# A change to a kernel

A Trainium2 kernel in raw Bass. Each change is traced through the code before it is run; then its result is given, and at the end why.

## The inputs

From the reference program:

~~~python
kernel_name = 'mk_metaformer_d1_conv_nchw128_348d61'
_drawn_inputs = setup_inputs
def setup_inputs(seed: int = 0):
    np.random.seed(seed)
    _w = jnp.asarray
    def _rec_inputs():
        import jax
        import jax.numpy as jnp
        _gk = jax.random.key(seed)
        x = -0.000125 + 0.9999 * jax.random.normal(jax.random.fold_in(_gk, 1), (16, 128, 128, 128), jnp.float32)
        return x
    x = _rec_inputs()
    def _L0_conv_setup():
        import jax, jax.numpy as jnp
        import numpy as np
        HEADS = 4
        DIM_HEAD = 32
        DIM = 128
        HIDDEN = HEADS * DIM_HEAD
        key = jax.random.key(seed)
        k1, k2, k3, k4 = jax.random.split(key, 4)
        b, c, h, w = (16, DIM, 128, 128)
        x = jax.random.normal(k1, (b, c, h, w), dtype=jnp.float32)
        w_qkv = jax.random.normal(k2, (HIDDEN * 3, DIM), dtype=jnp.float32) * (1.0 / np.sqrt(DIM))
        w_out = jax.random.normal(k3, (DIM, HIDDEN), dtype=jnp.float32) * (1.0 / np.sqrt(HIDDEN))
        b_out = jax.random.normal(k4, (DIM,), dtype=jnp.float32) * 0.01
        g = jnp.ones((DIM,), dtype=jnp.float32)
        return {'x': x, 'w_qkv': w_qkv, 'w_out': w_out, 'b_out': b_out, 'g': g}
    _L0_conv_all = _L0_conv_setup()
    _L0_conv_in = {k: v for k, v in _L0_conv_all.items() if k in ('w_qkv', 'w_out', 'b_out', 'g', )}
    del _L0_conv_all
    def _L0_ffn_setup():
        import jax, jax.numpy as jnp
        import numpy as np
        BN_EPS = 1e-05
        key = jax.random.key(seed)
        k1, k2, k3 = jax.random.split(key, 3)
        B, T, I, H = (64, 2048, 128, 128)
        x = jax.random.normal(k1, (B, T, I), dtype=jnp.float32)
        W = jax.random.normal(k2, (H, I), dtype=jnp.float32) * (1.0 / np.sqrt(I))
        V = jnp.linalg.qr(jax.random.normal(k3, (H, H), dtype=jnp.float32))[0]
        gamma = jnp.ones((H,), dtype=jnp.float32)
        beta = jnp.zeros((H,), dtype=jnp.float32)
        return {'x': x, 'W': W, 'V': V, 'gamma': gamma, 'beta': beta}
    _L0_ffn_all = _L0_ffn_setup()
    _L0_ffn_in = {k: v for k, v in _L0_ffn_all.items() if k in ('W', 'V', 'gamma', 'beta', )}
    del _L0_ffn_all
    return {
        "x": x,
        "L0_conv_w_qkv": _L0_conv_in["w_qkv"],
        "L0_conv_w_out": _L0_conv_in["w_out"],
        "L0_conv_b_out": _L0_conv_in["b_out"],
        "L0_conv_g": _L0_conv_in["g"],
        "L0_ffn_W": _L0_ffn_in["W"],
        "L0_ffn_V": _L0_ffn_in["V"],
        "L0_ffn_gamma": _L0_ffn_in["gamma"],
        "L0_ffn_beta": _L0_ffn_in["beta"],
    }
def setup_inputs(seed=0):
    import zlib
    import numpy as np
    out = dict(_drawn_inputs(seed))
    spreads = {'L0_conv_g': (1.0, 0.2), 'L0_ffn_gamma': (1.0, 0.6), 'L0_ffn_beta': (0.0, 0.556)}
    factors = {'L0_conv_w_qkv': 8.0, 'L0_conv_w_out': 8.0}
    for name, (base, spread) in spreads.items():
        noise = np.random.default_rng([zlib.crc32(name.encode()), seed]).standard_normal(out[name].shape)
        drawn = base * np.exp(spread * noise) if base else spread * noise
        out[name] = jnp.asarray(drawn.astype(out[name].dtype))
    for name, factor in factors.items():
        out[name] = (out[name] * factor).astype(out[name].dtype)
    return out
~~~

## The kernel

This version passes the check below. Parts that the changes do not touch are left out, as marked.

~~~python
import numpy as np
import concourse.bass as bass
from concourse import mybir
from contextlib import ExitStack
F32 = mybir.dt.float32
BF16 = mybir.dt.bfloat16
I32 = mybir.dt.int32
ALU = mybir.AluOpType
ACT = mybir.ActivationFunctionType
AX = mybir.AxisListType.X
C = 128
HEADS = 4
DH = C // HEADS
CH = 512
TL = CH // 128
SEG = 1024
SG = 4
ST = CH // SG
T = 64
GS = 4
NG = T // GS
RING = 2
CONTRACT = 1.01
HEAD = 8
def build(nc, x, w_qkv, w_out, b_out, g, W, V, gamma, beta, out):
    B, _, N = x.shape
    NC = N // CH
    J = N // SEG
    NB = SEG // T
    COLS = B * J
    CC = COLS // 2
    XP = 1
    IPM = SEG // ST
    TOK = B * N
    assert J % SG == 0 and IPM % 4 == 0 and ST % T == 0 and SG % XP == 0 and NB % 2 == 0 and CC * GS <= 512
    assert NC > HEAD and NC % 8 == 0 and B % 2 == 0
    x1_s = nc.dram_tensor("x1_scratch", (NB, C, COLS, T), F32).ap()
    r_s = nc.dram_tensor("r_scratch", (3, NB, XP, T, COLS // XP), BF16).ap()
    x_v = x.rearrange("b c (m s n) -> b c m s n", s=SG, n=SEG)
    with ExitStack() as ctx:
        def sem(name):
            return ctx.enter_context(nc.semaphore(name))
        def sb(name, shape, dt=F32, stack=ctx):
            return stack.enter_context(nc.sbuf_tensor(name, shape, dt))
        bank = [ctx.enter_context(nc.psum_tensor(f"bank{i}", [C, 512], F32)) for i in range(8)]
        ident = sb("ident", [C, C])
        VT = sb("VT", [C, C])
        WzT = sb("WzT", [C, C])
        zbias = sb("zbias", [C, 1])
        r_all = sb("r_all", [C, TOK // C])
        ones = sb("ones", [64, C], BF16)
        y = [sb(f"y{c}", [C, RING, GS, CC]) for c in range(2)]
        y_start = [sb(f"y_start{c}", [C, CC]) for c in range(2)]
        n_sweeps = sb("n_sweeps", [1, 1], I32)
        w_in, ident_ok = sem("w_in"), sem("ident_ok")
        wT_ps, cert = sem("wT_ps"), sem("cert")
        wT_sb, setup, setup_pool, dve_chain = (sem(s) for s in ("wT_sb", "setup", "setup_pool", "dve_chain"))
        x_in = [sem(f"x_in{i}") for i in range(4)]
        xT_ps, x_bn, x_mv, x_var, x_rstd, x_mr, stat, ln = (
            sem(s) for s in ("xT_ps", "x_bn", "x_mv", "x_var", "x_rstd", "x_mr", "stat", "ln"))
        xh_ps, xh_sb, k_ps, kc_max, k_max, ek_sb, ekT_ps, ekT_sb, g_ps, z_upd, g_upd = (
            sem(s) for s in ("xh_ps", "xh_sb", "k_ps", "kc_max", "k_max", "ek_sb", "ekT_ps", "ekT_sb", "g_ps", "z_upd", "g_upd"))
        q_ps, q_max, q_sub, q_exp, q_tot, q_rec, q_nrm, qh_ps, qh_sb = (
            sem(s) for s in ("q_ps", "q_max", "q_sub", "q_exp", "q_tot", "q_rec", "q_nrm", "qh_ps", "qh_sb"))
        img_init, img_rz, gs_sb, gT_ps, gT_sb, ctx_ps, ctx_sb, m_ps, m_sb = (
            sem(s) for s in ("img_init", "img_rz", "gs_sb", "gT_ps", "gT_sb", "ctx_ps", "ctx_sb", "m_ps", "m_sb"))
        x2_in = [sem(f"x2_in{i}") for i in range(4)]
        q_in = [sem(f"q_in{i}") for i in range(4)]
        o_ps, o_sq, o_sum, o_var, o_rstd, o_nrm, on_ps, x1_sb, x1T_ps, s_bn, s_mv, s_var, s_rstd, gram_ps, s_kept, thT_sb = (
            sem(s) for s in ("o_ps", "o_sq", "o_sum", "o_var", "o_rstd", "o_nrm", "on_ps", "x1_sb", "x1T_ps", "s_bn", "s_mv", "s_var",
                             "s_rstd", "gram_ps", "s_kept", "thT_sb"))
        W_mid = sem("W_mid")
        x1_st = [sem(f"x1_st{i}") for i in range(4)]
        r_perm, r_split, r_st = (sem(s) for s in ("r_perm", "r_split", "r_st"))
        bn_c, bn_ps, bn_var, bn_veps, bn_rstd, bn_w, bn_wps, bn_done = (
            sem(s) for s in ("bn_c", "bn_ps", "bn_var", "bn_veps", "bn_rstd", "bn_w", "bn_wps", "bn_done"))
        settled = {e.engine: sem(f"settled_{n}") for n, e in (("sp", nc.sync), ("pool", nc.gpsimd), ("dve", nc.vector))}
        r_in = [sem(f"r_in{p}") for p in range(2)]
        x1_in = [sem(f"x1_in{p}") for p in range(2)]
        out_st = [sem(f"out_st{p}") for p in range(2)]
        start_ok = [sem(f"start_ok{c}") for c in range(2)]
        r_ps = [sem(f"r_ps{c}") for c in range(2)]
        th_ok = [sem(f"th_ok{c}") for c in range(2)]
        z_done = [sem(f"z_done{c}") for c in range(2)]
        pre_ps = [sem(f"pre_ps{c}") for c in range(2)]
        y_sb = [sem(f"y_sb{c}") for c in range(2)]
        slot_free = [sem(f"slot_free{c}") for c in range(2)]
        a = ExitStack()
        def sa(name, shape, dt=F32):
            return sb(name, shape, dt, a)
        wqkv_in = sa("wqkv_in", [C, 3, C])
        wout_in = sa("wout_in", [C, C])
        W_in = sa("W_in", [C, C])
# ... lines 94 to 97 left out
        WoT = sa("WoT", [C, C])
        bias_rows = sa("bias_rows", [C, C])
        WT = sa("WT", [C, C])
        head_mask = sa("head_mask", [C, C])
        tmp = sa("tmp", [C, C])
        small = sa("small", [C, 16])
        cert_row = sa("cert_row", [1, 4])
        minus_half = sa("minus_half", [C, TL])
        veps = sa("veps", [C, 3, TL])
        zeros = sa("zeros", [C, C + 1])
        rP = sa("rP", [C, IPM, COLS])
        rS = sa("rS", [C, 3, IPM, COLS], BF16)
        cov = sa("cov", [C, C + 1])
        Wz = sa("Wz", [C, C])
        xin = sa("xin", [C, 4, CH])
        bn6 = sa("bn6", [C, TL, 6])
        mv = sa("mv", [C, 2, TL, 2])
        rstd = sa("rstd", [C, 2, TL])
        nmr = sa("nmr", [C, 2, TL])
        mr = sa("mr", [C, TL])
        xhT = sa("xhT", [C, 4, TL, C])
        xh = sa("xh", [C, 2, CH])
        nmax = sa("nmax", [C, 2])
        ncmax = sa("ncmax", [C, 1])
        alpha = sa("alpha", [C, 4])
        zc = sa("zc", [C, 4])
        Z = sa("Z", [C, 1])
        G = sa("G", [C, C])
        Gs = sa("Gs", [C, C])
        GT = sa("GT", [C, C])
        ctxT = sa("ctxT", [C, C])
        MT = sa("MT", [C, C])
        ek = sa("ek", [C, 2, CH])
        ekT = sa("ekT", [C, 2, CH])
        q_mx = sa("q_mx", [C, TL * HEADS])
        qs = sa("qs", [C, 4, CH])
        q_sum = sa("q_sum", [C, TL * HEADS])
        q_inv = sa("q_inv", [C, 2, TL * HEADS])
        qhT = sa("qhT", [C, 2, CH])
        q_image = sa("q_image", [C, N])
        x2in = sa("x2in", [C, 4, CH])
        qin = sa("qin", [C, 4, CH])
        sq = sa("sq", [C, 2, CH])
        ssq = sa("ssq", [C, 2, TL])
        orstd = sa("orstd", [C, 2, TL])
        onT = sa("onT", [C, 2, CH])
        s6 = sa("s6", [C, TL, 6])
        smv = sa("smv", [C, 2, TL, 2])
        srstd = sa("srstd", [C, 2, TL])
        thT = sa("thT", [C, 2, TL, C + 1])
        x1o = sa("x1o", [C, 4, CH])
        gram = bank[0]
        xT_b = [bank[1], bank[2]]
        xh_b, k_b, q_b, tr_b, ekT_b = bank[3], bank[4], bank[5], bank[6], bank[7]
        o_b, on_b = [bank[1], bank[2]], bank[3]
        x1T_b = [bank[4], bank[7]]
        def settle(eng):
            eng.sem_inc(settled[eng.engine], 1)
        class Step:
            def __init__(self, b, s, k=None):
                self.b, self.s, self.k = b, s, k
            def has(self, lag):
                if self.k is None:
                    return 0 <= self.s - lag < NC
                assert self.s >= lag
                return True
            def local(self, lag):
                return self.s - lag if self.k is None else self.k * 4 + (self.s - lag)
            def later_image(self):
                return not (isinstance(self.b, int) and self.b == 0)
            def upto(self, lag):
                return self.b * NC + self.local(lag) + 1
            def slot(self, lag, ring):
                return (self.s - lag) % ring
            def in_slot(self, lag, ring):
                c = (self.s - lag) // ring + 1
                return self.b * (NC // ring) + (c if self.k is None else c + self.k * (4 // ring))
        A1_DEPTH, A2_DEPTH = 4, 5
        EARLY = A2_DEPTH - 1
        def images(eng, a1, mixer, a2):
            def loop(b, step):
                with eng.Fori(0, (NC - HEAD) // 4) as k:
                    for s in range(HEAD, HEAD + 4):
                        step(Step(b, s, k))
# ... lines 182 to 200 left out
        def store_r(eng, half):
            dst = r_s.rearrange("e (i k) x t q -> e k t i (x q)", k=ST // T)
            for e in range(3):
                eng.wait_ge(r_split, e + 1)
                for k in range(half, ST // T, 2):
                    eng.dma_start(dst[e, k], rS[k * T:(k + 1) * T, e]).then_inc(r_st, 16)
# ... lines 207 to 217 left out
        SWEEP = NB * NG
        y0 = [yb[:].rearrange("p (x b j) -> p x b j", x=XP, j=J // XP) for yb in y_start]
        def load_x1(sp, blk, p):
            sp.dma_start(x1_t[p][:], x1_s[bass.ds(blk, 1)].rearrange("o c s t -> (o c) s t")).then_inc(x1_in[p], 16)
        def scan_dma(sp):
            def load_r(blk, p):
                sp.dma_start(r_t[r_rows[p]], r_s[:, bass.ds(blk, 1)].rearrange("e o x t q -> e (o x) t q")).then_inc(r_in[p], 16)
# ... lines 225 to 227 left out
            with sp.Fori(0, sweeps) as w:
                def loads(blk, p, used, stored):
                    if used is not None:
                        for c in range(2):
                            sp.wait_ge(th_ok[c], used)
                            settle(sp)
                    load_r(blk, p)
                    if stored is not None:
                        sp.wait_ge(out_st[p], stored)
                        settle(sp)
                    load_x1(sp, blk, p)
                def store(blk, p):
                    for c in range(2):
                        sp.wait_ge(slot_free[c], w * SWEEP + blk * NG + NG + RING)
                        settle(sp)
                    src = x1_t[p][:].rearrange("c (b j) t -> c b j t", j=J)
                    for b in range(B):
                        sp.dma_start(out_v[bass.ds(blk, 1), :, b].rearrange("o c j t -> (o c) j t"), src[:, b]).then_inc(out_st[p], 16)
                stores = w * (NB // 2)
                loads(0, 0, None, None)
                loads(1, 1, w * SWEEP + NG, None)
                with sp.Fori(0, (NB - 2) // 2) as k:
                    for p in range(2):
# ... lines 251 to 254 left out
                for p in range(2):
                    sp.wait_ge(out_st[p], (stores + NB // 2) * 16 * B)
                    settle(sp)
        def scan_tensor(pe):
            def block_steps(group, p, loaded, start, ahead):
                def r_piece(g, c):
                    q, h = (p, g) if g < NG else (1 - p, g - NG)
                    if h == 0 and c == 0:
                        pe.wait_ge(r_in[q], 16 * (loaded if q == p else loaded + 1 - p))
                    if not isinstance(group, int) or group + g > 0:
                        pe.wait_ge(th_ok[c], group + g)
                    pe.matmul(r_b[c][:, 0:GS * CC], ones[r_rows[q]], r_t[r_rows[q], :, h * GS:(h + 1) * GS, c * (CC // XP):(c + 1) * (CC // XP)]
                              .rearrange("e x u q -> e u x q"), start=True, stop=True).then_inc(r_ps[c], 1)
                def z_piece(g, u, c):
                    if u == 0:
                        pe.wait_ge(th_ok[c], group + g + 1)
                    i = pe.matmul(z_b[c][g % 2][:, u * CC:(u + 1) * CC], WzT[:], th_t[c][:, g % 2, u, :],
                                  start=(u == 0), stop=False, skip_group_check=True)
                    if u == GS - 1:
                        i.then_inc(z_done[c], 1)
# ... lines 275 to 305 left out
            with pe.Fori(0, sweeps) as w:
# ... lines 307 to 309 left out
                with pe.Fori(0, NB // 2 - 1) as k:
                    for i in range(2):
                        block_steps(first + (2 * k + 1 + i) * NG, 1 - i, half + k + 2, None, True)
                block_steps(first + (NB - 1) * NG, 1, half + NB // 2 + 1, None, False)
        def scan_scalar(act):
            def block_steps(group, used):
                for g in range(NG):
                    for u in range(GS):
                        for c in range(2):
                            act.wait_ge(pre_ps[c], (group + g) * GS + u + 1)
                            if u == 0 and used is not None:
                                act.wait_ge(slot_free[c], used + g + 1)
                            act.activation(y[c][:, g % RING, u, :], z_b[c][g % 2][:, u * CC:(u + 1) * CC], ACT.Sigmoid,
                                           bias=zbias[:]).then_inc(y_sb[c], 1)
            act.wait_ge(bn_done, 1)
            block_steps(0, None)
            sweeps = act.value_load(n_sweeps[0:1, 0:1], min_val=1, max_val=J)
            with act.Fori(0, sweeps) as w:
                with act.Fori(0, NB) as k:
                    block_steps(w * SWEEP + k * NG + NG, w * SWEEP + k * NG)
        def scan_vector(dve):
            def block_steps(group, p, loaded, first, ahead):
                def scale(g, c):
                    q, h = (p, g) if g < NG else (1 - p, g - NG)
                    if h == 0 and c == 0:
                        dve.wait_ge(x1_in[q], 16 * (loaded if q == p else loaded + 1 - p))
                    dve.wait_ge(r_ps[c], group + g + 1)
                    if not isinstance(group, int) or group + g > 1:
                        dve.wait_ge(z_done[c], group + g - 1)
                    dve.tensor_tensor(th_t[c][:, g % 2].rearrange("p u (x q) -> p u x q", x=XP),
                                      x1_t[q][:, c * CC:(c + 1) * CC, h * GS:(h + 1) * GS].rearrange("p (q x) u -> p u x q", x=XP),
                                      r_b[c][:, 0:GS * CC].rearrange("p (u x q) -> p u x q", u=GS, x=XP),
                                      ALU.mult).then_inc(th_ok[c], 1)
                if first:
                    for g in range(2):
                        for c in range(2):
                            scale(g, c)
                for g in range(NG):
                    if g + 2 < NG or ahead and g == NG - 1:
                        for c in range(2):
                            scale(min(g + 2, NG), c)
                if ahead:
                    for c in range(2):
                        scale(NG + 1, c)
            for c in range(2):
                dve.memset(y_start[c][:], 0.0).then_inc(start_ok[c], 1)
# ... lines 356 to 372 left out
        def scan_pool(pool):
            def block_adds(group, p):
                for g in range(NG):
                    for c in range(2):
                        pool.wait_ge(y_sb[c], (group + g + 1) * GS)
                        dst = x1_t[p][:, c * CC:(c + 1) * CC, g * GS:(g + 1) * GS].rearrange("p (q x) u -> p q x u", x=XP)
                        pool.tensor_tensor(dst, dst, y[c][:, g % RING, :, :].rearrange("p u (x q) -> p q x u", x=XP),
                                           ALU.add).then_inc(slot_free[c], 1)
            sweeps = pool.value_load(n_sweeps[0:1, 0:1], min_val=1, max_val=J)
            with pool.Fori(0, sweeps) as w:
# ... lines 383 to 388 left out
        def _(sp):
            sp.dma_start(wqkv_in[:], w_qkv.rearrange("(a p) c -> p a c", p=C)).then_inc(w_in, 16)
            sp.dma_start(wout_in[:], w_out).then_inc(w_in, 16)
            sp.dma_start(W_in[:], W).then_inc(w_in, 16)
# ... lines 393 to 397 left out
            def chunk(b, m, i):
                n = i % IPM * ST
                return x_v[b, :, bass.ds(m + i // IPM, 1), :, n:n + ST].rearrange("c o s n -> c (o s) n")
            def load_a1(b, m, i):
                sp.dma_start(xin[:, i % 4, :].rearrange("c (s n) -> c s n", n=ST), chunk(b, m, i)).then_inc(x_in[i % 4], 16)
            def load_x2(b, m, i):
                sp.dma_start(x2in[:, i % 4, :].rearrange("c (s n) -> c s n", n=ST), chunk(b, m, i)).then_inc(x2_in[i % 4], 16)
            def load_q(m, i):
                sp.dma_start(qin[:, i % 4, :], q_image[:, bass.ds((IPM * m + i) * CH, CH)]).then_inc(q_in[i % 4], 16)
            def store_x1(b, m, i):
                nb = ST // T
                sp.wait_ge(x1_sb, b * NC + IPM * m + i + 1)
                src = x1o[:, i % 4, :].rearrange("c (s k t) -> c k s t", k=nb, t=T)
                for k in range(nb):
                    sp.dma_start(x1_s[i * nb + k, :, bass.ds(b * J + SG * m, SG), :], src[:, k]).then_inc(x1_st[i % 4], 16)
            def one_image(b, first, last):
                E = NC // IPM
                L = NC // 4
                def turn1(m, i):
                    sp.wait_ge(xT_ps, b * NC + IPM * m + i + 1)
                    load_a1(b, m, i + 4)
                with sp.Fori(0, E - 1) as m:
# ... lines 420 to 425 left out
                if not first:
                    for u in range(4):
                        sp.wait_ge(x1_st[u], b * L * 16 * (ST // T))
                        settle(sp)
                sp.wait_ge(qh_sb, (b + 1) * NC)
                settle(sp)
                for i in range(4):
                    load_q(0, i)
# ... lines 434 to 436 left out
                def turn2(m, i, ahead=True):
                    if ahead:
                        sp.wait_ge(o_ps, b * NC + IPM * m + i + 1)
                        load_q(m, i + 4)
                    store_x1(b, m, i)
                    if ahead:
                        load_x2(b, m, i + 4)
# ... lines 444 to 448 left out
            for i in range(4):
                load_a1(0, 0, i)
            one_image(0, True, B == 1)
            if B > 2:
                with sp.Fori(1, B - 1) as b:
                    one_image(b, False, False)
            one_image(B - 1, False, True)
            for u in range(4):
                sp.wait_ge(x1_st[u], B * NC * 4 * (ST // T))
            sp.wait_ge(gram_ps, B * NC)
            load_x1(sp, NB - 1, 1)
            store_r(sp, 0)
            sp.wait_ge(r_st, 3 * (ST // T) * 16)
            scan_dma(sp)
        @block.tensor
        def _(pe):
            pe.wait_ge(w_in, 8 * 16)
            pe.wait_ge(ident_ok, 1)
            srcs = [wqkv_in[:, 0, :], wqkv_in[:, 1, :], wqkv_in[:, 2, :], wout_in[:]]
            for i, s in enumerate(srcs):
                pe.transpose(bank[1][:, i * C:(i + 1) * C], s, ident[:]).then_inc(wT_ps, 1)
            pe.wait_ge(W_mid, 1)
            for i, s in enumerate([W_in[:], V_in[:]]):
                pe.transpose(bank[2][:, i * C:(i + 1) * C], s, ident[:]).then_inc(wT_ps, 1)
            pe.wait_ge(wT_sb, 6)
            pe.matmul(bank[3][:, 0:C], VT[:], VT[:], start=True, stop=True).then_inc(wT_ps, 1)
            pe.wait_ge(cert, 1)
            pe.transpose(bank[3][0:1, C:2 * C], small[:, 0:1], ident[:]).then_inc(wT_ps, 1)
            pe.matmul(gram[:, 0:C + 1], zeros[:, 0:C], zeros[:], start=True, stop=False, skip_group_check=True)
            pe.wait_ge(setup, 1)
            def step(S):
                if S.has(0):
                    pe.wait_ge(x_in[S.slot(0, 4)], 16 * S.in_slot(0, 4))
                    if S.has(2):
                        pe.wait_ge(ln, S.upto(2))
                    elif S.later_image():
                        pe.wait_ge(o_nrm, S.b * NC)
                    for t in range(TL):
                        i = pe.transpose(xT_b[S.slot(0, 2)][:, t * C:(t + 1) * C], xin[:, S.slot(0, 4), t * C:(t + 1) * C], ident[:])
                    i.then_inc(xT_ps, 1)
                if S.has(2):
                    pe.wait_ge(xh_sb, S.upto(2))
                    if S.has(3):
                        pe.wait_ge(ek_sb, S.upto(3))
                    elif S.later_image():
                        pe.wait_ge(thT_sb, S.b * NC - 1)
                    pe.matmul(k_b[:], WkT[:], xh[:, S.slot(2, 2), :], start=True, stop=True).then_inc(k_ps, 1)
                if S.has(4):
                    pe.wait_ge(q_nrm, S.upto(4))
                    pe.wait_ge(g_upd, S.upto(4))
                    for t in range(TL):
                        i = pe.transpose(tr_b[:, t * C:(t + 1) * C], qhT[:, S.slot(4, 2), t * C:(t + 1) * C], ident[:])
                    i.then_inc(qh_ps, 1)
                if S.has(2):
                    if S.has(3):
                        pe.wait_ge(q_sub, S.upto(3))
                    for t in range(TL):
                        i = pe.matmul(q_b[:, t * C:(t + 1) * C], xh[:, S.slot(2, 2), t * C:(t + 1) * C], WqT[:], start=True, stop=True)
                    i.then_inc(q_ps, 1)
                if S.has(1):
                    pe.wait_ge(ln, S.upto(1))
                    if S.has(2):
                        pe.wait_ge(xh_sb, S.upto(2))
                    elif S.later_image():
                        pe.wait_ge(x1_sb, S.b * NC)
                    for t in range(TL):
                        i = pe.transpose(xh_b[:, t * C:(t + 1) * C], xhT[:, S.slot(1, 4), t, :], ident[:])
                    i.then_inc(xh_ps, 1)
                if S.has(3):
                    pe.wait_ge(ekT_sb, S.upto(3))
                    if S.has(4):
                        pe.wait_ge(qh_sb, S.upto(4))
                    for t in range(TL):
                        i = pe.matmul(tr_b[:, 0:C], ekT[:, S.slot(3, 2), t * C:(t + 1) * C], xhT[:, S.slot(3, 4), t, :],
                                      start=(t == 0), stop=(t == TL - 1))
                    i.then_inc(g_ps, 1)
                if S.has(2):
                    pe.wait_ge(ek_sb, S.upto(2))
                    if S.has(3):
                        pe.wait_ge(ekT_sb, S.upto(3))
                    elif S.later_image():
                        pe.wait_ge(thT_sb, S.b * NC)
                    for t in range(TL):
                        i = pe.transpose(ekT_b[:, t * C:(t + 1) * C], ek[:, S.slot(2, 2), t * C:(t + 1) * C], ident[:])
                    i.then_inc(ekT_ps, 1)
            def mixer(b):
                pe.wait_ge(qh_sb, (b + 1) * NC)
                pe.wait_ge(q_sub, (b + 1) * NC)
                pe.wait_ge(ekT_sb, (b + 1) * NC)
                pe.wait_ge(gs_sb, b + 1)
                pe.transpose(tr_b[:, 0:C], Gs[:], ident[:]).then_inc(gT_ps, 1)
                pe.wait_ge(gT_sb, b + 1)
                pe.matmul(tr_b[:, C:2 * C], WvT[:], GT[:], start=True, stop=True).then_inc(ctx_ps, 1)
                pe.wait_ge(ctx_sb, b + 1)
                pe.matmul(tr_b[:, 0:C], ctxT[:], WoT[:], start=True, stop=True).then_inc(m_ps, 1)
                pe.wait_ge(m_sb, b + 1)
# ... lines 545 to 570 left out
                        i = pe.matmul(gram[:, 0:C + 1], thT[:, S.slot(5, 2), t, 0:C], thT[:, S.slot(5, 2), t, :], start=False, stop=False,
                                      skip_group_check=True)
                    i.then_inc(gram_ps, 1)
            images(pe, step, mixer, step2)
            pe.wait_ge(bn_c, 1)
            pe.matmul(bank[1][:, 0:C + 1], WT[:], cov[:], start=True, stop=True).then_inc(bn_ps, 1)
            pe.wait_ge(bn_w, 1)
            pe.transpose(bank[2][:, 0:C], Wz[:], ident[:]).then_inc(bn_wps, 1)
            pe.wait_ge(bn_done, 1)
            scan_tensor(pe)
        @block.scalar
        def _(act):
            act.wait_ge(wT_ps, 6)
            for i, d in enumerate([WqT[:], WkT[:], WvT[:], WoT[:]]):
                act.copy(d, bank[1][:, i * C:(i + 1) * C]).then_inc(wT_sb, 1)
            for i, d in enumerate([WT[:], VT[:]]):
                act.copy(d, bank[2][:, i * C:(i + 1) * C]).then_inc(wT_sb, 1)
            def step(S):
                if S.has(1):
                    act.wait_ge(stat, S.upto(1))
                    if S.has(5):
                        act.wait_ge(g_ps, S.upto(5))
                    p = S.slot(1, 2)
                    for t in range(TL):
                        i = act.activation(xhT[:, S.slot(1, 4), t, :], xT_b[p][:, t * C:(t + 1) * C], ACT.Identity,
                                           bias=nmr[:, p, t:t + 1], scale=rstd[:, p, t:t + 1])
                    i.then_inc(ln, 1)
                if S.has(3):
                    act.wait_ge(q_sub, S.upto(3))
                    act.activation(qs[:, S.slot(3, 4), :], qs[:, S.slot(3, 4), :], ACT.Exp).then_inc(q_exp, 1)
                if S.has(3):
                    act.wait_ge(ekT_ps, S.upto(3))
                    if S.has(5):
                        act.wait_ge(g_ps, S.upto(5))
                    act.copy(ekT[:, S.slot(3, 2), :], ekT_b[:]).then_inc(ekT_sb, 1)
                if S.has(4):
                    act.wait_ge(qh_ps, S.upto(4))
                    act.copy(q_image[:, bass.ds(S.local(4) * CH, CH)], tr_b[:]).then_inc(qh_sb, 1)
                if S.has(2):
                    act.wait_ge(k_max, S.upto(2))
                    if S.has(6):
                        act.wait_ge(g_upd, S.upto(6))
                    a4, p = S.slot(2, 4), S.slot(2, 2)
                    act.activation(alpha[:, a4:a4 + 1], nmax[:, 1 - p:2 - p], ACT.Exp, bias=nmax[:, p:p + 1], scale=-1.0)
                    if S.has(4):
                        act.wait_ge(ekT_ps, S.upto(4))
                    act.activation(ek[:, p, :], k_b[:], ACT.Exp, bias=nmax[:, p:p + 1],
                                   accum_out=zc[:, a4:a4 + 1]).then_inc(ek_sb, 1)
                if S.has(1):
                    act.wait_ge(xh_ps, S.upto(1))
                    if S.has(3):
                        act.wait_ge(q_ps, S.upto(3))
                    act.copy(xh[:, S.slot(1, 2), :], xh_b[:]).then_inc(xh_sb, 1)
            def mixer(b):
                act.wait_ge(gT_ps, b + 1)
                act.copy(GT[:], tr_b[:, 0:C]).then_inc(gT_sb, 1)
            def step2(S):
                if S.has(5):
# ... lines 629 to 632 left out
                    for t in range(TL):
                        i = act.activation(thT[:, p, t, 0:C], x1T_b[p][:, t * C:(t + 1) * C], ACT.Copy, scale=srstd[:, p, t:t + 1])
                    i.then_inc(thT_sb, 1)
                if S.has(0):
# ... lines 637 to 641 left out
                if S.has(1):
# ... lines 643 to 646 left out
                    for t in range(TL):
                        i = act.activation(onT[:, p, t * C:(t + 1) * C], o_b[p][:, t * C:(t + 1) * C], ACT.Copy,
                                           scale=orstd[:, p, t:t + 1])
                    i.then_inc(o_nrm, 1)
            images(act, step, mixer, step2)
            store_r(act, 1)
            scan_scalar(act)
        @block.gpsimd
        def _(pool):
            pool.memset(minus_half[:], -0.5)
            pool.memset(ident[:], 0.0).then_inc(setup_pool, 1)
            pool.wait_ge(setup_pool, 1)
            pool.affine_select(out=ident[:], in_=ident[:], compare_op=ALU.not_equal, fill=1.0, base=0,
                               pattern=[[-1, C]], channel_multiplier=1).then_inc(ident_ok, 1)
            def step(S):
                if S.has(0):
                    p = S.slot(0, 2)
                    pool.wait_ge(x_mv, S.upto(0))
                    settle(pool)
                    pool.tensor_scalar(veps[:, 0, :], mv[:, p, :, 1], 1e-6, None, ALU.add).then_inc(x_var, 1)
                    if S.has(2):
                        pool.wait_ge(ln, S.upto(2))
                    pool.wait_ge(x_var, S.upto(0))
                    pool.tensor_tensor(rstd[:, p, :], veps[:, 0, :], minus_half[:], ALU.pow).then_inc(x_rstd, 1)
                    pool.wait_ge(x_rstd, S.upto(0))
                    pool.tensor_tensor(mr[:], mv[:, p, :, 0], rstd[:, p, :], ALU.mult).then_inc(x_mr, 1)
                    pool.wait_ge(x_mr, S.upto(0))
                    settle(pool)
                    pool.tensor_scalar(nmr[:, p, :], mr[:], -1.0, None, ALU.mult).then_inc(stat, 1)
                if S.has(3):
                    pool.wait_ge(q_rec, S.upto(3))
                    if S.has(5):
                        pool.wait_ge(qh_ps, S.upto(5))
                    pool.tensor_tensor(qhT[:, S.slot(3, 2), :].rearrange("q (h d) -> q h d", d=DH),
                                       qs[:, S.slot(3, 4), :].rearrange("q (h d) -> q h d", d=DH),
                                       q_inv[:, S.slot(3, 2), :].unsqueeze(2).to_broadcast([C, TL * HEADS, DH]),
                                       ALU.mult).then_inc(q_nrm, 1)
            def mixer(b):
                pass
            def step2(S):
                if S.has(4):
                    p = S.slot(4, 2)
                    pool.wait_ge(s_mv, S.upto(4))
                    if S.has(5):
                        pool.wait_ge(s_rstd, S.upto(5))
                    settle(pool)
                    pool.tensor_scalar(veps[:, 2, :], smv[:, p, :, 1], 1e-5, None, ALU.add).then_inc(s_var, 1)
                    if S.has(6):
                        pool.wait_ge(thT_sb, S.upto(6))
# ... lines 696 to 698 left out
                if S.has(0):
                    p = S.slot(0, 2)
                    pool.wait_ge(o_sum, S.upto(0))
                    if S.has(1):
                        pool.wait_ge(o_rstd, S.upto(1))
                    settle(pool)
                    pool.tensor_scalar(veps[:, 1, :], ssq[:, p, :], 1.0 / C, 1e-5, ALU.mult, ALU.add).then_inc(o_var, 1)
                    if S.has(2):
                        pool.wait_ge(o_nrm, S.upto(2))
# ... lines 708 to 710 left out
            pool.wait_ge(bn_var, 1)
            pool.tensor_scalar(small[:, 13:14], small[:, 9:10], 1e-5, None, ALU.add).then_inc(bn_veps, 1)
            pool.wait_ge(bn_veps, 1)
            pool.tensor_tensor(small[:, 10:11], small[:, 13:14], minus_half[:, 0:1], ALU.pow).then_inc(bn_rstd, 1)
            pool.wait_ge(bn_done, 1)
            scan_pool(pool)
        @block.vector
        def _(dve):
            step_n = [0]
            def chain(ins):
                step_n[0] += 1
                ins.then_inc(dve_chain, 1)
                dve.wait_ge(dve_chain, step_n[0])
            chain(dve.memset(head_mask[:], 0.0))
            for h in range(HEADS):
                dve.memset(head_mask[h * DH:(h + 1) * DH, h * DH:(h + 1) * DH], 1.0)
            dve.memset(zeros[:], 0.0)
            dve.memset(ones[:], 1.0)
            chain(dve.memset(thT[:, :, :, C:C + 1], 1.0))
            dve.wait_ge(w_in, 8 * 16)
            chain(dve.tensor_reduce(small[:, 3:4], b_rows[:], AX, ALU.add))
            chain(dve.tensor_scalar(small[:, 4:5], small[:, 3:4], 1.0 / C, None, ALU.mult))
            chain(dve.tensor_scalar(bias_rows[:], b_rows[:], small[:, 4:5], 1.0 / HEADS, ALU.subtract, ALU.mult))
            chain(dve.tensor_reduce(small[:, 14:15], W_in[:], AX, ALU.add))
            chain(dve.tensor_scalar(small[:, 15:16], small[:, 14:15], 1.0 / C, None, ALU.mult))
            dve.tensor_scalar(W_in[:], W_in[:], small[:, 15:16], None, ALU.subtract).then_inc(W_mid, 1)
            dve.wait_ge(W_mid, 1)
            dve.wait_ge(wT_sb, 6)
            chain(dve.tensor_reduce(small[:, 1:2], WoT[:], AX, ALU.add))
            chain(dve.tensor_scalar(small[:, 2:3], small[:, 1:2], 1.0 / C, None, ALU.mult))
            chain(dve.tensor_scalar(WoT[:], WoT[:], small[:, 2:3], None, ALU.subtract))
            dve.wait_ge(wT_ps, 7)
            dve.tensor_reduce(small[:, 0:1], bank[3][:, 0:C], AX, ALU.add, apply_absolute_value=True).then_inc(cert, 1)
            dve.wait_ge(wT_ps, 8)
            chain(dve.tensor_reduce(cert_row[:, 0:1], bank[3][0:1, C:2 * C], AX, ALU.max))
            chain(dve.tensor_scalar(cert_row[:, 1:2], cert_row[:, 0:1], CONTRACT, None, ALU.is_le))
            dve.tensor_scalar(n_sweeps[:], cert_row[:, 1:2], float(1 - J), float(J), ALU.mult, ALU.add).then_inc(setup, 1)
            def step(S):
                if S.s == 0 and S.k is None:
                    dve.memset(nmax[:, 1:2], 3e38).then_inc(img_init, 1)
                    dve.memset(Z[:], 0.0).then_inc(img_init, 1)
                    dve.memset(G[:], 0.0).then_inc(img_init, 1)
                if S.has(0):
                    p = S.slot(0, 2)
                    dve.wait_ge(xT_ps, S.upto(0))
                    if S.has(1):
                        dve.wait_ge(x_mv, S.upto(1))
                    for t in range(TL):
                        i = dve.bn_stats(bn6[:, t, :], xT_b[p][:, t * C:(t + 1) * C])
                    i.then_inc(x_bn, 1)
                if S.has(2):
                    p = S.slot(2, 2)
                    dve.wait_ge(k_ps, S.upto(2))
                    if S.has(3):
                        dve.wait_ge(k_max, S.upto(3))
                    dve.tensor_reduce(ncmax[:], k_b[:], AX, ALU.max, negate=True).then_inc(kc_max, 1)
                if S.has(0):
                    p = S.slot(0, 2)
                    if S.has(2):
                        dve.wait_ge(stat, S.upto(2))
                    dve.wait_ge(x_bn, S.upto(0))
                    settle(dve)
                    for t in range(TL):
                        i = dve.bn_aggr(mv[:, p, t, :], bn6[:, t, :])
                    i.then_inc(x_mv, 1)
                if S.has(2):
                    p = S.slot(2, 2)
                    dve.wait_ge(kc_max, S.upto(2))
                    if S.has(3):
                        dve.wait_ge(ek_sb, S.upto(3))
                    else:
                        dve.wait_ge(img_init, 3 * S.b + 3)
                    dve.tensor_tensor(nmax[:, p:p + 1], nmax[:, 1 - p:2 - p], ncmax[:], ALU.min).then_inc(k_max, 1)
                if S.has(3):
                    a4 = S.slot(3, 4)
                    dve.wait_ge(q_exp, S.upto(3))
                    if S.has(4):
                        dve.wait_ge(q_rec, S.upto(4))
                    dve.tensor_reduce(q_sum[:], qs[:, a4, :].rearrange("q (h d) -> q h d", d=DH), AX, ALU.add).then_inc(q_tot, 1)
                    dve.wait_ge(ek_sb, S.upto(3))
                    if S.has(4):
                        dve.wait_ge(z_upd, S.upto(4))
                    dve.scalar_tensor_tensor(Z[:], Z[:], alpha[:, a4:a4 + 1], zc[:, a4:a4 + 1],
                                             ALU.mult, ALU.add).then_inc(z_upd, 1)
                    dve.wait_ge(q_tot, S.upto(3))
                    if S.has(5):
                        dve.wait_ge(q_nrm, S.upto(5))
                    dve.reciprocal(q_inv[:, S.slot(3, 2), :], q_sum[:]).then_inc(q_rec, 1)
                if S.has(2):
# ... lines 800 to 802 left out
                    qv = q_b[:].rearrange("q (h d) -> q h d", d=DH)
                    dve.tensor_reduce(q_mx[:], qv, AX, ALU.max).then_inc(q_max, 1)
                if S.has(3):
                    dve.wait_ge(g_ps, S.upto(3))
                    if S.has(4):
                        dve.wait_ge(g_upd, S.upto(4))
                    dve.scalar_tensor_tensor(G[:], G[:], alpha[:, a4:a4 + 1], tr_b[:, 0:C],
                                             ALU.mult, ALU.add).then_inc(g_upd, 1)
                if S.has(2):
                    dve.wait_ge(q_max, S.upto(2))
                    if S.has(6):
                        dve.wait_ge(q_nrm, S.upto(6))
                    dve.tensor_tensor(qs[:, S.slot(2, 4), :].rearrange("q (h d) -> q h d", d=DH), qv,
                                      q_mx[:].unsqueeze(2).to_broadcast([C, TL * HEADS, DH]), ALU.subtract).then_inc(q_sub, 1)
            def mixer(b):
                dve.wait_ge(z_upd, (b + 1) * NC)
                dve.reciprocal(small[:, 5:6], Z[:]).then_inc(img_rz, 1)
                dve.wait_ge(img_rz, b + 1)
                dve.wait_ge(g_upd, (b + 1) * NC)
                dve.tensor_scalar(Gs[:], G[:], small[:, 5:6], DH ** -0.5 / N, ALU.mult, ALU.mult).then_inc(gs_sb, 1)
                dve.wait_ge(ctx_ps, b + 1)
                dve.tensor_tensor(ctxT[:], tr_b[:, C:2 * C], head_mask[:], ALU.mult).then_inc(ctx_sb, 1)
                dve.wait_ge(m_ps, b + 1)
                dve.tensor_tensor(MT[:], tr_b[:, 0:C], bias_rows[:], ALU.add).then_inc(m_sb, 1)
            def step2(S):
                if S.has(2):
# ... lines 829 to 831 left out
                    if S.has(6):
                        dve.wait_ge(x1T_ps, S.upto(6))
                        dve.wait_ge(x1_st[u], 16 * (ST // T) * S.in_slot(6, 4))
                    dve.scalar_tensor_tensor(x1o[:, u, :], on_b[:], cols_in[:, 2:3], x2in[:, u, :], ALU.mult, ALU.add).then_inc(x1_sb, 1)
                if S.has(0):
                    p = S.slot(0, 2)
                    dve.wait_ge(o_sq, S.upto(0))
                    if S.has(2):
                        dve.wait_ge(o_var, S.upto(2))
                    dve.tensor_reduce(ssq[:, p, :], sq[:, p, :].rearrange("n (t c) -> n t c", c=C), AX, ALU.add).then_inc(o_sum, 1)
                if S.has(3):
                    p = S.slot(3, 2)
# ... lines 844 to 853 left out
                if S.has(3):
# ... lines 855 to 857 left out
                    dve.wait_ge(s_bn, S.upto(3))
                    settle(dve)
                    for t in range(TL):
                        i = dve.bn_aggr(smv[:, p, t, :], s6[:, t, :])
# ... lines 862 to 869 left out
            for e in range(3):
                dve.tensor_copy(rS[:, e], rP[:]).then_inc(r_split, 1)
                dve.wait_ge(r_split, e + 1)
                if e < 2:
                    chain(dve.tensor_tensor(rP[:], rP[:], rS[:, e], ALU.subtract))
            dve.wait_ge(gram_ps, B * NC)
            dve.tensor_scalar(cov[:], gram[:, 0:C + 1], 1.0 / TOK, None, ALU.mult).then_inc(bn_c, 1)
            dve.wait_ge(bn_ps, 1)
            chain(dve.tensor_tensor(tmp[:], bank[1][:, 0:C], W_in[:], ALU.mult))
            chain(dve.tensor_reduce(small[:, 6:7], tmp[:], AX, ALU.add))
            chain(dve.tensor_copy(small[:, 7:8], bank[1][:, C:C + 1]))
            chain(dve.tensor_tensor(small[:, 8:9], small[:, 7:8], small[:, 7:8], ALU.mult))
            dve.tensor_tensor(small[:, 9:10], small[:, 6:7], small[:, 8:9], ALU.subtract).then_inc(bn_var, 1)
            dve.wait_ge(bn_rstd, 1)
            chain(dve.tensor_tensor(small[:, 11:12], small[:, 10:11], cols_in[:, 0:1], ALU.mult))
            dve.tensor_scalar(Wz[:], W_in[:], small[:, 11:12], None, ALU.mult).then_inc(bn_w, 1)
            chain(dve.tensor_tensor(small[:, 12:13], small[:, 7:8], small[:, 11:12], ALU.mult))
            chain(dve.tensor_tensor(zbias[:], cols_in[:, 1:2], small[:, 12:13], ALU.subtract))
            dve.wait_ge(bn_wps, 1)
            dve.tensor_copy(WzT[:], bank[2][:, 0:C]).then_inc(bn_done, 1)
            scan_vector(dve)
_INS = ["x", "L0_conv_w_qkv", "L0_conv_w_out", "L0_conv_g", "L0_conv_b_out", "L0_ffn_W", "L0_ffn_V", "L0_ffn_gamma", "L0_ffn_beta"]
def program(nc, shapes):
    t = {n: nc.dram_tensor(f"in_{n}", s, F32, kind="ExternalInput").ap() for n, s in shapes.items()}
    out = nc.dram_tensor("out", shapes["x"], F32, kind="ExternalOutput").ap()
    build(nc, t["x"].rearrange("b c h w -> b c (h w)"), t["L0_conv_w_qkv"], t["L0_conv_w_out"], t["L0_conv_b_out"],
          t["L0_conv_g"], t["L0_ffn_W"], t["L0_ffn_V"], t["L0_ffn_gamma"], t["L0_ffn_beta"],
          out.rearrange("b c h w -> b c (h w)"))
def kernel(**inputs):
    import concourse.bacc as bacc
    from concourse.bass_utils import run_bass_kernel_spmd
    nc = bacc.Bacc("TRN2", target_bir_lowering=False, num_devices=1)
    arrays = {n: np.ascontiguousarray(inputs[n]) for n in _INS}
    program(nc, {n: arrays[n].shape for n in _INS})
    r = run_bass_kernel_spmd(nc, [{f"in_{n}": arrays[n] for n in _INS}], core_ids=[0])
    return r.results[0]["out"]
~~~

## The check

Each version is built for the chip and then run in the instruction-level simulator with its race detector on. The run must end, and the outputs must be finite and agree with the reference within bounds. A version can fail by a data race, a semaphore race, a deadlock, NaN or inf, wrong values, a read of memory that it has not written, or a refusal by the build. The simulator fills memory that was never written with NaN and refuses most reads of bytes that still belong to an earlier tile.

## Change 1, to the kernel above

~~~diff
--- before.py
+++ after.py
@@ -56,8 +56,8 @@
         wT_ps, cert = sem("wT_ps"), sem("cert")
         wT_sb, setup, setup_pool, dve_chain = (sem(s) for s in ("wT_sb", "setup", "setup_pool", "dve_chain"))
         x_in = [sem(f"x_in{i}") for i in range(4)]
-        xT_ps, x_bn, x_mv, x_var, x_rstd, x_mr, stat, ln = (
-            sem(s) for s in ("xT_ps", "x_bn", "x_mv", "x_var", "x_rstd", "x_mr", "stat", "ln"))
+        xT_ps, xT_sb, x_bn, x_mv, x_var, x_rstd, ln = (
+            sem(s) for s in ("xT_ps", "xT_sb", "x_bn", "x_mv", "x_var", "x_rstd", "ln"))
         xh_ps, xh_sb, k_ps, kc_max, k_max, ek_sb, ekT_ps, ekT_sb, g_ps, z_upd, g_upd = (
             sem(s) for s in ("xh_ps", "xh_sb", "k_ps", "kc_max", "k_max", "ek_sb", "ekT_ps", "ekT_sb", "g_ps", "z_upd", "g_upd"))
         q_ps, q_max, q_sub, q_exp, q_tot, q_rec, q_nrm, qh_ps, qh_sb = (
@@ -69,7 +69,7 @@
         o_ps, o_sq, o_sum, o_var, o_rstd, o_nrm, on_ps, x1_sb, x1T_ps, s_bn, s_mv, s_var, s_rstd, gram_ps, s_kept, thT_sb = (
             sem(s) for s in ("o_ps", "o_sq", "o_sum", "o_var", "o_rstd", "o_nrm", "on_ps", "x1_sb", "x1T_ps", "s_bn", "s_mv", "s_var",
                              "s_rstd", "gram_ps", "s_kept", "thT_sb"))
-        W_mid = sem("W_mid")
+        W_mid, qkv_mid = sem("W_mid"), sem("qkv_mid")
         x1_st = [sem(f"x1_st{i}") for i in range(4)]
         r_perm, r_split, r_st = (sem(s) for s in ("r_perm", "r_split", "r_st"))
         bn_c, bn_ps, bn_var, bn_veps, bn_rstd, bn_w, bn_wps, bn_done = (
@@ -113,8 +113,8 @@
         bn6 = sa("bn6", [C, TL, 6])
         mv = sa("mv", [C, 2, TL, 2])
         rstd = sa("rstd", [C, 2, TL])
-        nmr = sa("nmr", [C, 2, TL])
-        mr = sa("mr", [C, TL])
+        w_mean = sa("w_mean", [C, 3])
+        xTs = sa("xTs", [C, 2, CH])
         xhT = sa("xhT", [C, 4, TL, C])
         xh = sa("xh", [C, 2, CH])
         nmax = sa("nmax", [C, 2])
@@ -464,6 +464,7 @@
         def _(pe):
             pe.wait_ge(w_in, 8 * 16)
             pe.wait_ge(ident_ok, 1)
+            pe.wait_ge(qkv_mid, 1)
             srcs = [wqkv_in[:, 0, :], wqkv_in[:, 1, :], wqkv_in[:, 2, :], wout_in[:]]
             for i, s in enumerate(srcs):
                 pe.transpose(bank[1][:, i * C:(i + 1) * C], s, ident[:]).then_inc(wT_ps, 1)
@@ -480,7 +481,8 @@
                 if S.has(0):
                     pe.wait_ge(x_in[S.slot(0, 4)], 16 * S.in_slot(0, 4))
                     if S.has(2):
-                        pe.wait_ge(ln, S.upto(2))
+                        pe.wait_ge(xT_sb, S.upto(2))
+                        pe.wait_ge(x_bn, S.upto(2))
                     elif S.later_image():
                         pe.wait_ge(o_nrm, S.b * NC)
                     for t in range(TL):
@@ -586,15 +588,11 @@
             for i, d in enumerate([WT[:], VT[:]]):
                 act.copy(d, bank[2][:, i * C:(i + 1) * C]).then_inc(wT_sb, 1)
             def step(S):
-                if S.has(1):
-                    act.wait_ge(stat, S.upto(1))
-                    if S.has(5):
-                        act.wait_ge(g_ps, S.upto(5))
-                    p = S.slot(1, 2)
-                    for t in range(TL):
-                        i = act.activation(xhT[:, S.slot(1, 4), t, :], xT_b[p][:, t * C:(t + 1) * C], ACT.Identity,
-                                           bias=nmr[:, p, t:t + 1], scale=rstd[:, p, t:t + 1])
-                    i.then_inc(ln, 1)
+                if S.has(0):
+                    act.wait_ge(xT_ps, S.upto(0))
+                    if S.has(2):
+                        act.wait_ge(ln, S.upto(2))
+                    act.copy(xTs[:, S.slot(0, 2), :], xT_b[S.slot(0, 2)][:]).then_inc(xT_sb, 1)
                 if S.has(3):
                     act.wait_ge(q_sub, S.upto(3))
                     act.activation(qs[:, S.slot(3, 4), :], qs[:, S.slot(3, 4), :], ACT.Exp).then_inc(q_exp, 1)
@@ -664,15 +662,16 @@
                     pool.wait_ge(x_mv, S.upto(0))
                     settle(pool)
                     pool.tensor_scalar(veps[:, 0, :], mv[:, p, :, 1], 1e-6, None, ALU.add).then_inc(x_var, 1)
-                    if S.has(2):
-                        pool.wait_ge(ln, S.upto(2))
+                    if S.has(1):
+                        pool.wait_ge(ln, S.upto(1))
                     pool.wait_ge(x_var, S.upto(0))
                     pool.tensor_tensor(rstd[:, p, :], veps[:, 0, :], minus_half[:], ALU.pow).then_inc(x_rstd, 1)
                     pool.wait_ge(x_rstd, S.upto(0))
-                    pool.tensor_tensor(mr[:], mv[:, p, :, 0], rstd[:, p, :], ALU.mult).then_inc(x_mr, 1)
-                    pool.wait_ge(x_mr, S.upto(0))
-                    settle(pool)
-                    pool.tensor_scalar(nmr[:, p, :], mr[:], -1.0, None, ALU.mult).then_inc(stat, 1)
+                    pool.wait_ge(xT_sb, S.upto(0))
+                    if S.has(4):
+                        pool.wait_ge(g_ps, S.upto(4))
+                    pool.tensor_tensor(xhT[:, S.slot(0, 4), :, :], xTs[:, p, :].rearrange("n (t c) -> n t c", c=C),
+                                       rstd[:, p, :].unsqueeze(2).to_broadcast([C, TL, C]), ALU.mult).then_inc(ln, 1)
                 if S.has(3):
                     pool.wait_ge(q_rec, S.upto(3))
                     if S.has(5):
@@ -728,6 +727,9 @@
             dve.memset(ones[:], 1.0)
             chain(dve.memset(thT[:, :, :, C:C + 1], 1.0))
             dve.wait_ge(w_in, 8 * 16)
+            chain(dve.tensor_reduce(w_mean[:], wqkv_in[:], AX, ALU.add))
+            chain(dve.tensor_scalar(w_mean[:], w_mean[:], 1.0 / C, None, ALU.mult))
+            dve.tensor_tensor(wqkv_in[:], wqkv_in[:], w_mean[:].unsqueeze(2).to_broadcast([C, 3, C]), ALU.subtract).then_inc(qkv_mid, 1)
             chain(dve.tensor_reduce(small[:, 3:4], b_rows[:], AX, ALU.add))
             chain(dve.tensor_scalar(small[:, 4:5], small[:, 3:4], 1.0 / C, None, ALU.mult))
             chain(dve.tensor_scalar(bias_rows[:], b_rows[:], small[:, 4:5], 1.0 / HEADS, ALU.subtract, ALU.mult))
@@ -767,7 +769,7 @@
                 if S.has(0):
                     p = S.slot(0, 2)
                     if S.has(2):
-                        dve.wait_ge(stat, S.upto(2))
+                        dve.wait_ge(x_rstd, S.upto(2))
                     dve.wait_ge(x_bn, S.upto(0))
                     settle(dve)
                     for t in range(TL):
~~~

### Trace

1. The diff, hunk by hunk.
- Semaphores `x_mr`, `stat` removed; `xT_sb` added.
- Semaphore `qkv_mid` added.
- SBUF: `nmr`, `mr` removed; `w_mean` [128,3] and `xTs` [128,2,512] fp32 added.
- PE setup waits `qkv_mid` before the weight transposes.
- PE step, lag 0: the wait on `ln` before writing `xT_b` (banks 1, 2) becomes waits on `xT_sb` and `x_bn`.
- ACT step: the lag-1 normalising activation into `xhT` is replaced by a lag-0 `act.copy` of `xT_b[slot]` into `xTs`, incrementing `xT_sb`.
- Pool step: `ln` wait moves to lag 1; Pool writes `xhT = xTs * rstd` and increments `ln`.
- DVE setup: centres the rows of `wqkv_in` through `w_mean`, increments `qkv_mid`.
- DVE step: the wait before `bn_aggr` moves from `stat` to `x_rstd`.

2. Constants. N = 16384, NC = 32, TL = 4. `upto(lag)` is b·32 + (s − lag) + 1. The body of `images` is partly left out; the trace uses the printed `step` functions only.

3. Arithmetic. Old: xh = (x − mean)·rstd, then W·xh. New: (W − rowmean(W))·(x·rstd). The sum over c of (W[p,c] − w̄[p])·x[c] equals the sum of W[p,c]·(x[c] − mean), so q and k agree. For v, G = ekT·xhT is multiplied by `WvT` in `mixer`, contracting over c, so centring `wqkv_in[:, 2, :]` removes the mean there too. The reduce over X of [128,3,128] gives [128,3], the shape of `w_mean`. Values stay the same up to rounding.

4. Setup order. The DVE lines follow `dve.wait_ge(w_in, 8 * 16)`; the reduce and scale are chained, so the subtract sees a finished `w_mean`. PE reads `wqkv_in` only after `qkv_mid` ≥ 1, which the subtract raises on completion. The wait on `W_mid` comes later on PE and DVE raises it without needing PE. No cycle arises.

5. Who touches `xT_b[p]` now? Chunk s: PE writes bank 1 + (s mod 2) and raises `xT_ps` to s+1.
- DVE: `dve.wait_ge(xT_ps, S.upto(0))`, then four `bn_stats(bn6[:, t, :], xT_b[p][:, t*C:(t+1)*C])`.
- ACT: `act.wait_ge(xT_ps, S.upto(0))`, then `act.copy(xTs[...], xT_b[slot][:])`, all 512 columns on all 128 partitions.
Question: does anything order these two readers of one bank?

6. The old order. The removed ACT block waited `stat` ≥ upto(1). Pool raised `stat` after `x_mv`, DVE raised `x_mv` after `dve.wait_ge(x_bn, S.upto(0))`, and `x_bn` rides on the last `bn_stats`. So the ACT read of the bank came after the DVE reads. That wait went with the block, together with the `g_ps` wait.

7. The new order, by hand.
- b=0, s=0: ACT waits `xT_ps` ≥ 1 only, since `has(2)` is false. DVE issues three memsets, waits `xT_ps` ≥ 1 (`has(1)` false), and reads bank 1. The ACT setup copies out of bank 1 are done long before. Both engines are released by the same increment and read bank 1 together.
- s=1: ACT waits `xT_ps` ≥ 2; DVE waits `xT_ps` ≥ 2 and `x_mv` ≥ 1. Bank 2, again no link.
- s=10: ACT adds `ln` ≥ 9, which covers chunk 8 and implies `x_bn` ≥ 9, not 11. DVE adds `x_mv` ≥ 10, its own semaphore. Earlier DVE waits on `ek_sb` and `q_exp` refer to ACT work issued before the copy of chunk 10.
- s=31: same pattern, `ln` ≥ 30.
DVE never waits on `xT_sb`, and ACT never waits on `x_bn` or `x_mv` for the current chunk.

8. Is read against read a fault? The Trainium skill, page "PSUM — Partial Sum Buffer", states that any two of TensorE, ScalarE and VectorE touching the same bank × quadrant at once raise `PSUM_COLLISION`, a ScalarE read against a VectorE read included, even on disjoint columns, and that colliding readers get wrong data. Both reads span all four quadrants of the same bank. This is an unordered PSUM bank conflict, present from the first chunk.

9. PE overwriting `xT_b`. Chunk s reuses the bank of chunk s−2. At s=2, PE waits `xT_sb` ≥ 1 and `x_bn` ≥ 1, the two readers of chunk 0. For s=0,1 of later images `o_nrm` ≥ b·32 is unchanged. Both readers are covered.

10. `xTs` ring of 2. ACT writes slot s mod 2 after `ln` ≥ upto(2), Pool's read of chunk s−2. Pool reads after `xT_sb` ≥ upto(0), so the slot is written before its first read. At s=0,1 of image b>0 there is no `ln` wait; PE waited `ln` for chunk 31 of the previous image before its `xh_b` transposes, and issues the new `xT_ps` transposes later behind further waits, so the chain holds through `xT_ps`.

11. `xhT` ring of 4. Pool writes slot s mod 4 after `g_ps` ≥ upto(4), the last PE reader of chunk s−4; at s=4 that is `g_ps` ≥ 1. This is the removed ACT wait restated one lag earlier. PE reads after `ln` ≥ upto(1). GpSimd's operands are all SBUF, which is legal.

12. `rstd`, `veps`, `mv`. `pow` waits `ln` ≥ upto(1), stronger than the s−2 reader of `rstd[:, p]` needs. `veps[:, 0]` is rewritten after the previous step's `x_rstd` wait. `mv[:, p]` is now read only by the `x_var` instruction, and `x_rstd` for chunk s−2 follows it, so DVE's new wait suffices.

13. Deadlock. PE step s transposes chunk s first, needing ACT and DVE step s−2. Pool step s needs `g_ps` for chunk s−4, issued in PE step s−1 behind `ln` for chunk s−2, from Pool step s−2. PE step s needs `ln` for chunk s−1 from Pool step s−1, which needs ACT's first instruction of step s−1 and DVE's `bn_aggr` of step s−1; that follows `k_ps` for chunk s−3, from PE step s−1. Every dependency points backwards.

14. Space. `xTs` adds 4096 bytes per partition, `w_mean` 12, and 48 leave. The total cannot be formed, since allocation lines are left out.

15. Weighing. The arithmetic, the rings and the wait graph close. The unordered ACT and DVE reads of bank 1 stand on every schedule from chunk 0, and they precede any output. A space refusal is possible but unsupported by the printed lines. The expected first failure is the PSUM bank conflict between `act.copy` and `bn_stats`.

Verdict before the run: it fails with a data race (chance of passing: 15 in 100).

### Result

The version failed with a data race.

~~~text
PsumBankConflict: PSUM bank conflict (core 0): Activation READ(bank1) and the earlier DVE READ(bank1) both use PSUM bank 1, partitions 0-31, and nothing orders them: the earlier instruction is DVE instruction #31 and engine Activation is only synchronized with DVE instructions through #24.
Prior Instruction I-9681 : DVE BNStats out=[dt.float32@bn6_set+18:[[24, 128], [1, 6]]] in=[dt.float32@bank1_set+384:[[512, 128], [1, 128]]]  update:S[x_bn]++1
Current Instruction I-6570 : ACT TensorCopy wait:S[xT_ps]>=1 out=[dt.float32@xTs_set:[[1024, 128], [1, 512]]] in=[dt.float32@bank1_set:[[512, 128], [1, 512]]]  update:S[xT_sb]++1
~~~

## Trying a fix

Steps 5 to 8 found it. After #24, three memsets (#25 to #27) and four `bn_stats` (#28 to #31) fit the code: #31 is chunk 0's last. The ACT copy waits only `xT_ps` ≥ 1. It needs `x_bn`, which step 9's PE wait already uses.

~~~diff
--- before.py
+++ after.py
@@ -593,4 +593,5 @@
                     if S.has(2):
                         act.wait_ge(ln, S.upto(2))
+                    act.wait_ge(x_bn, S.upto(0))
                     act.copy(xTs[:, S.slot(0, 2), :], xT_b[S.slot(0, 2)][:]).then_inc(xT_sb, 1)
                 if S.has(3):
~~~

`x_bn` rides on the last `bn_stats` of a chunk, so the ACT read of that bank follows all four DVE reads, and PE overwrites it only after both. Deadlock is unlikely: `bn_stats` of step s depends on ACT work of step s−1 at latest. The next `x_bn` increment follows the counted one through `x_mv`. The space was already accepted. A race in left-out code remains the main risk. Chance of passing: 87 in 100.

The patched version passed the check.

The pass confirms that the missing order between ACT and DVE was the fault, and no second one showed in the simulator; the patched version was not run on a chip. The patch cures the fault and adds only the order that this shared bank needs. It gives up the overlap of the `xTs` copy with the same chunk's `bn_stats`, and keeps the rest of the change. No other place to mend shows in the printed lines.

## Why change 1 failed

The Trainium skill's page "PSUM — Partial Sum Buffer" gives the rule: two engines may not use one bank × quadrant at once, reads included. Before the change, ACT's wait on `stat` kept its read behind DVE's, through `x_mv` and `x_bn`.

A run on a chip could go wrong too (none was made): by that page, overlapping reads raise `PSUM_COLLISION` with status 1004 and mostly return wrong data.

The trace in hindsight. Steps 5 to 8 decided it and hold: step 6 found the lost `stat` wait, step 7 the pair of readers, and step 8 the read-against-read rule. The cross-image arguments of steps 9 and 10 rested in part on the left-out body of `images`. Step 14 left the space total open. The result settles it: the build accepted the kernel, and the patched version has the same allocations. The patched version's pass also supports steps 3, 4 and 10 to 13 in the simulator. The trace named no second fault, and none showed.

To carry over. When a change moves a PSUM read to a different wait, list every engine that reads or writes the same bank and 32-partition quadrant, and check that semaphore waits, with each engine's queue order, keep every two accesses by different engines apart, reads against reads included. Accesses to different banks or different quadrants need no such order for this rule. Two readers on different engines released by the same producer increment are not ordered by that increment.
